# A change to a kernel

A Trainium2 kernel in Tile. Each change is traced through the code before it is run; then its result is given, and at the end why.

## The inputs

From the reference program:

~~~python
kernel_name = 'mk_perceiver_d4_seqx_r4_d57b8e'
~~~

The reference program's inputs, by name, type and shape:

~~~text
x: float32 [1, 128, 256]
ctx_1024: float32 [1, 12544, 256]
fside_SxS2_0: float32 [128, 12544]
fside_BxS2_0: float32 [1, 12544]
mask_BxS2_ik0: int32 [1, 12544]
mask_Bx1x1xS2_fk0: float32 [1, 1, 1, 12544]
L0_xattn_q_w: float32 [256, 256]
L0_xattn_q_b: float32 [256]
L0_xattn_k_w: float32 [256, 256]
L0_xattn_k_b: float32 [256]
L0_xattn_v_w: float32 [256, 256]
L0_xattn_v_b: float32 [256]
L0_attn_Wq: float32 [256, 256]
L0_attn_bq: float32 [256]
L0_attn_Wk: float32 [256, 256]
L0_attn_bk: float32 [256]
L0_attn_Wv: float32 [256, 256]
L0_attn_bv: float32 [256]
L0_ffn_Wg: float32 [256, 16]
L0_ffn_bg: float32 [16]
L0_ffn_w1: float32 [16, 256, 256]
L0_ffn_b1: float32 [16, 1]
L0_ffn_w2: float32 [16, 256, 256]
L0_ffn_b2: float32 [16, 1]
L0_ffn_w3: float32 [16, 256, 256]
L0_ffn_b3: float32 [16, 1]
L1_xattn_Wk: float32 [256, 256]
L1_xattn_bk: float32 [256]
L1_xattn_Wv: float32 [256, 256]
L1_xattn_bv: float32 [256]
L1_xattn_Wq: float32 [256, 256]
L1_xattn_bq: float32 [256]
L1_xattn_Wo: float32 [256, 256]
L1_xattn_bo: float32 [256]
L1_attn_Wq: float32 [256, 256]
L1_attn_Wk: float32 [256, 256]
L1_attn_Wv: float32 [256, 256]
L1_attn_Wb: float32 [256, 4]
L1_attn_conv_q_w: float32 [256, 4]
L1_attn_conv_k_w: float32 [256, 4]
L1_attn_conv_v_w: float32 [256, 4]
L1_attn_ms_w3: float32 [256, 3]
L1_attn_ms_w15: float32 [256, 15]
L1_attn_ms_w31: float32 [256, 31]
L1_attn_kernel_mix_w: float32 [192, 64]
L1_attn_channel_mixer_w: float32 [256, 256]
L1_attn_fusion_w1: float32 [268, 512]
L1_attn_fusion_b1: float32 [512]
L1_attn_fusion_w2: float32 [512, 12]
L1_attn_fusion_b2: float32 [12]
L1_attn_o_norm_w: float32 [64]
L1_attn_Wo: float32 [256, 256]
L1_ffn_gate_w: float32 [256, 8]
L1_ffn_w1: float32 [8, 256, 512]
L1_ffn_b1: float32 [8, 512]
L1_ffn_ln1_g: float32 [8, 512]
L1_ffn_ln1_b: float32 [8, 512]
L1_ffn_w2: float32 [8, 512, 256]
L1_ffn_b2: float32 [8, 256]
L1_ffn_ln_g: float32 [256]
L1_ffn_ln_b: float32 [256]
L2_xattn_wq: float32 [256, 256]
L2_xattn_bq: float32 [256]
L2_xattn_wk: float32 [256, 256]
L2_xattn_bk: float32 [256]
L2_xattn_wv: float32 [256, 256]
L2_xattn_bv: float32 [256]
L2_xattn_wo: float32 [256, 256]
L2_xattn_bo: float32 [256]
L2_attn_W: float32 [256, 768]
L2_ffn_w1: float32 [256, 1024]
L2_ffn_b1: float32 [1024]
L2_ffn_w2: float32 [1024, 256]
L2_ffn_b2: float32 [256]
L3_xattn_Wq: float32 [256, 256]
L3_xattn_bq: float32 [256]
L3_xattn_Wk: float32 [256, 256]
L3_xattn_bk: float32 [256]
L3_xattn_Wv: float32 [256, 256]
L3_xattn_bv: float32 [256]
L3_xattn_Wo: float32 [256, 256]
L3_xattn_bo: float32 [256]
L3_attn_ln_w: float32 [256]
L3_attn_ln_b: float32 [256]
L3_attn_w_qkv: float32 [768, 256]
L3_attn_w_out: float32 [256, 256]
L3_ffn_centroids: float32 [8, 256]
L3_ffn_ln_g: float32 [8, 256]
L3_ffn_ln_b: float32 [8, 256]
L3_ffn_w1: float32 [8, 1024, 256]
L3_ffn_b1: float32 [8, 1024]
L3_ffn_w2: float32 [8, 256, 1024]
L3_ffn_b2: float32 [8, 256]
~~~

## The kernel

This version passes the check below. Parts that the changes do not touch are left out, as marked.

~~~python
import math
from contextlib import ExitStack
import numpy as np
import concourse.bass as bass
import concourse.tile as tile
from concourse import mybir
from concourse._compat import with_exitstack
F32 = mybir.dt.float32
I32 = mybir.dt.int32
AF = mybir.ActivationFunctionType
ALU = mybir.AluOpType
AX = mybir.AxisListType
PSUM = bass.MemoryType.PSUM
DRAM = bass.MemoryType.DRAM
P = 128
D = 256
S2 = 12544
NKT = S2 // P
SB = 1024
ST = 512
NSB = -(-S2 // SB)
NST = -(-S2 // ST)
CROSS = ("l0x", "l1x", "l2x", "l3x")
# ... lines 24 to 33 left out
    ("l2x_qb", 4), ("l2x_kb", 2), ("l2f_b1", 8),
    ("l3x_qb", 4), ("l3x_kb", 2), ("l3a_w", 2), ("l3a_b", 2),
    ("l3f_c", 16), ("l3f_g", 16), ("l3f_b", 16), ("l3f_b1", 64), ("l3f_b2", 256),
]
ROWS = [
    ("l0x_vb", 256), ("l0a_vb", 256), ("l0f_b1", 16), ("l0f_b2", 16), ("l0f_b3", 16),
    ("l1x_vb", 256), ("l1x_ob", 256), ("l1a_fb2", 12), ("l1a_on", 64),
    ("l1f_lg", 256), ("l1f_lb", 256), ("l2x_vb", 256), ("l2x_ob", 256), ("l2f_b2", 256),
    ("l3x_vb", 256), ("l3x_ob", 256),
]
CONSTS = [("ident", 128), ("add_ge", 128), ("one_ge", 128), ("one_lt", 128), ("window", 128),
          ("cos", 64), ("sin", 64)]
def _offsets(table):
    out, at = {}, 0
    for name, n in table:
        out[name] = (at, n)
        at += n
    return out, at
COL_AT, NCOL = _offsets(COLS)
ROW_AT, NROW = _offsets(ROWS)
CONST_AT, NCONST = _offsets(CONSTS)
def _gelu_kinks():
    at = [0.25 * i for i in range(17)]
    even = [0.5 * a * math.erf(a / math.sqrt(2.0)) for a in at]
    slope = [(even[i + 1] - even[i]) / 0.25 for i in range(16)]
    return [(at[i], slope[i] - (slope[i - 1] if i else 0.0)) for i in range(16)]
class Net:
    def __init__(self, ctx, tc, io):
        self.tc, self.nc, self.io = tc, tc.nc, io
        nc = self.nc
        cp = ctx.enter_context(tc.tile_pool(name="const", bufs=1))
        self.small = ctx.enter_context(tc.tile_pool(name="small", bufs=2))
        self.xp = ctx.enter_context(tc.tile_pool(name="x", bufs=2))
# ... lines 67 to 73 stand in the diff
        self.cst = cp.tile([P, NCONST], F32, name="cst", tag="cst")
        nc.sync.dma_start(out=self.cst, in_=io["cst"])
        self.cols = cp.tile([P, NCOL], F32, name="cols", tag="cols")
        nc.scalar.dma_start(out=self.cols, in_=io["cols"])
        self.rows = cp.tile([P, NROW], F32, name="rows", tag="rows")
        nc.gpsimd.dma_start(out=self.rows, in_=io["rows"].to_broadcast([P, NROW]))
        self.eps = {}
        for e in (EPS, 1e-6):
            t = cp.tile([P, 1], F32, name=f"eps{len(self.eps)}", tag=f"eps{len(self.eps)}")
            nc.vector.memset(t, e)
            self.eps[e] = t
# ... lines 85 to 90 stand in the diff
    def col(self, name):
        at, n = COL_AT[name]
        return self.cols[:, at : at + n]
    def row(self, name):
        at, n = ROW_AT[name]
        return self.rows[:, at : at + n]
    def one(self, name):
        if self.every:
            self.count += 1
            if self.count % self.every == 0:
# ... lines 101 to 120 stand in the diff
                vx = self.dp.tile([4, P, n // P, 68], F32, name=f"{name}_vx{b}",
                                  tag=f"{name}_vx{b}")
                self.kx[name, b], self.vx[name, b] = kx, vx
# ... lines 124 to 130 stand in the diff
        name, b, n, row, kx = self.blocks[at]
        nc, s = self.nc, b * SB
        if b == 0:
            w = self.bp.tile([P, 1024], F32, name=f"{name}_kvw", tag="kvw", bufs=2)
            nc.sync.dma_start(out=w, in_=self.io[f"w_{name}_kv"])
            self.kvw[name] = w
        c = self.bp.tile([P, 2, SB], F32, name=f"{name}_c{b}", tag="ctx", bufs=2)
        nc.sync.dma_start(out=c[:, :, :n],
                          in_=self.io["ctxT"][:, s : s + n].rearrange("(c p) k -> p c k", p=P))
        self.ctx[name, b] = c
        for i, src in enumerate((self.io["ones"], row)):
            nc.gpsimd.dma_start(out=kx[:, i, :], in_=src[:, s : s + n].to_broadcast([16, n]))
    def project(self, at, name, b, n, kx, vx):
        nc = self.nc
        s = b * SB
        t = {}
        def keys(half, a, m, last):
            if half == 0 and a == 0:
                if at == 0:
                    self.load(0)
                self.load(at + 1)
            wk = self.kvw[name][:, 0:512].rearrange("p (c f) -> p c f", c=2)
            if a == 0:
                t["k"] = self.bp.tile([P, SB], F32, name=f"{name}_ks{b}_{half}", tag="kst")
            ps = self.bank(f"{name}_k{half}_{s + a}")
            self.mm(ps[:, :m], [wk[:, c, half * P : (half + 1) * P] for c in range(2)],
                    [self.ctx[name, b][:, c, a : a + m] for c in range(2)])
            nc.scalar.activation(t["k"][:, a : a + m], ps[:, :m], AF.Identity,
                                 bias=self.col(f"{name}_kb")[:, half : half + 1])
            if last:
                for h in range(8):
                    nc.gpsimd.dma_start(out=kx[8 * half + h, 2:18, :],
                                        in_=t["k"][16 * h : 16 * h + 16, :n])
        def values(a, last):
            wv = self.kvw[name][:, 512:1024].rearrange("p (c f) -> p c f", c=2)
            if a % 4 == 0:
                t["v"] = self.bp.tile([P, 4, 4, 68], F32, name=f"{name}_vs{b}_{a}", tag="vst")
                ones = t["v"].rearrange("p g a (j e) -> p (g a j) e", e=17)
                nc.gpsimd.memset(ones[:, :, 16:17], 1.0)
            ps = self.bank(f"{name}_v{s // P + a}")
            for i in range(2):
                self.mm(ps.rearrange("p (g i f) -> p g i f", g=4, i=2)[:, :, i, :],
                        [self.ctx[name, b][:, c, (a + i) * P : (a + i + 1) * P] for c in range(2)],
                        [wv[:, c, :].rearrange("p (g f) -> p g f", g=4) for c in range(2)])
            out = t["v"][:, :, a % 4 : a % 4 + 2, :].rearrange("p g a (j e) -> p g (a j) e", e=17)
            src = ps.rearrange("p (g j e) -> p g j e", g=4, e=16)
            if self.side:
                nc.scalar.copy(out[:, :, :, 0:16], src)
            else:
                nc.vector.tensor_copy(out[:, :, :, 0:16], src)
            if last or a % 4 == 2:
                lo = a // 4 * 4
                nc.gpsimd.dma_start(
                    out=vx[:, :, lo : a + 2, :].rearrange("g p a e -> p g (a e)"),
                    in_=t["v"][:, :, : a + 2 - lo, :].rearrange("p g a e -> p g (a e)"))
        out = []
# ... lines 187 to 195 stand in the diff
        while self.loaded < min(len(self.plan), at + 2):
            name, i = self.plan[self.loaded]
            src = self.io[name] if i is None else self.io[name][i]
            t = self.wp.tile([P, WT], F32, name=f"w{self.loaded}", tag="w")
            self.nc.gpsimd.dma_start(out=t[:, : src.shape[1]], in_=src)
            self.tiles[self.plan[self.loaded]] = t
            self.loaded += 1
        return self.tiles.pop(key)
    def rstd(self, var, eps, n, name):
        nc = self.nc
        s = self.small.tile([P, n], F32, name=f"{name}_s", tag=f"sd{n}")
        nc.scalar.activation(s, var, AF.Sqrt, bias=self.eps[eps])
        r = self.small.tile([P, n], F32, name=f"{name}_r", tag=f"rs{n}")
        nc.vector.reciprocal(r, s)
        return r
    def norm(self, out, x, name):
        nc = self.nc
        st = self.small.tile([P, nc.vector.BN_STATS_DIM], F32, name=f"{name}_st", tag="bnst")
        nc.vector.bn_stats(out=st, in_=x)
        mv = self.small.tile([P, nc.vector.BN_AGGR_DIM], F32, name=f"{name}_mv", tag="bnmv")
        nc.vector.bn_aggr(out=mv, in_=st)
        r = self.rstd(mv[:, 1:2], EPS, 1, name)
        nc.vector.tensor_scalar(out=out, in0=x, scalar1=mv[:, 0:1], scalar2=r,
                                op0=ALU.subtract, op1=ALU.mult)
    def transposed(self, pool, src, name, tag=None):
        nc = self.nc
        n = src.shape[1] // P
        out = pool.tile([P, n, P], F32, name=f"{name}T", tag=tag or f"{name}T")
        for at in range(0, n, 4):
            m = min(4, n - at)
            ps = self.one(f"{name}T_ps{at}")
            for j in range(m):
                nc.tensor.transpose(ps[:, j * P : (j + 1) * P],
                                    src[:, (at + j) * P : (at + j + 1) * P], self.ident)
# ... lines 230 to 233 left out
        xn = pool.tile([P, D], F32, name=f"{name}_xn", tag="xn")
        self.norm(xn, self.x, name)
        return xn, self.transposed(pool, xn, f"{name}_xn", tag="xnT")
    def mm(self, out, lhs, rhs):
        for i, (a, b) in enumerate(zip(lhs, rhs, strict=True)):
            self.nc.tensor.matmul(out, a, b, start=(i == 0), stop=(i == len(lhs) - 1))
    def softmax(self, pool, s, n, name, scale=1.0):
        nc = self.nc
        p, _, m = s.shape
        mx = self.small.tile([P, n], F32, name=f"{name}_mx", tag=f"smx{n}")[:p]
        nc.vector.tensor_reduce(out=mx, in_=s, axis=AX.X, op=ALU.max)
        nc.vector.tensor_tensor(out=s, in0=s, in1=mx.unsqueeze(2).to_broadcast([p, n, m]),
                                op=ALU.subtract)
        nc.scalar.activation(s, s, AF.Exp, scale=scale)
        sm = self.small.tile([P, n], F32, name=f"{name}_sm", tag=f"ssm{n}")[:p]
        nc.vector.tensor_reduce(out=sm, in_=s, axis=AX.X, op=ALU.add)
        rs = self.small.tile([P, n], F32, name=f"{name}_rs", tag=f"srs{n}")[:p]
        nc.vector.reciprocal(rs, sm)
        nc.vector.tensor_tensor(out=s, in0=s, in1=rs.unsqueeze(2).to_broadcast([p, n, m]),
                                op=ALU.mult)
    def first_max(self, pool, v, name):
        nc = self.nc
        mx = self.small.tile([P, 1], F32, name=f"{name}_m", tag="fm_m")
        nc.vector.tensor_reduce(out=mx, in_=v, axis=AX.X, op=ALU.max)
        order = self.small.tile([P, 8], F32, name=f"{name}_o", tag="fm_o")
        nc.vector.scalar_tensor_tensor(out=order, in0=v, scalar=mx, in1=self.rank8,
                                       op0=ALU.is_equal, op1=ALU.mult)
        nc.vector.tensor_reduce(out=mx, in_=order, axis=AX.X, op=ALU.max)
        hot = self.small.tile([P, 8], F32, name=f"{name}_h", tag=f"{name}_h")
        nc.vector.tensor_scalar(out=hot, in0=order, scalar1=mx, scalar2=None, op0=ALU.is_equal)
        return hot
    def add_to_x(self, parts, name):
        for i, part in enumerate(parts):
# ... lines 267 to 277 stand in the diff
            ep = es.enter_context(tc.tile_pool(name=f"{name}_e", bufs=2))
            w = self.weight((f"w_{name}", None))
            wq = w[:, 0:1024].rearrange("p (c f) -> p c f", c=2)
            wo = w[:, 1024:1536].rearrange("p (c f) -> p c f", c=2)
            xn, xnT = self.normed(pool, name)
            ps = self.bank(f"{name}_q")
            for g in range(4):
                self.mm(ps[:, g * P : (g + 1) * P], [wq[:, c, g * P : (g + 1) * P] for c in range(2)],
                        [xnT[:, c, :] for c in range(2)])
            qb = []
            for g in range(4):
                q = pool.tile([P, P], F32, name=f"{name}_qb{g}", tag=f"qb{g}")
                nc.vector.tensor_scalar(out=q, in0=ps[:, g * P : (g + 1) * P],
                                        scalar1=self.col(f"{name}_qb")[:, g : g + 1],
                                        scalar2=0.25, op0=ALU.add, op1=ALU.mult)
                qb.append(q)
            zero = pool.tile([1, P], F32, name=f"{name}_zero", tag="zero")
            nc.gpsimd.memset(zero, 0.0)
            lows = []
            for i in range(2):
                low = pool.tile([P, P], F32, name=f"{name}_low{i}", tag=f"low{i}")
                nc.gpsimd.memset(low, 0.0)
                lows.append(low)
            o = pool.tile([P, D], F32, name=f"{name}_o", tag="o")
            kt, vt, ft, gt, mxs, es_, acc = {}, {}, {}, {}, {}, {}, {}
            def fetch_k(k):
                g, i = divmod(k, NST)
                if g > 3:
                    return
# ... lines 307 to 313 stand in the diff
                        nc.sync.dma_start(out=t[32 * j : 32 * j + 18, :n],
                                          in_=self.kx[name, b][4 * g + j])
                    kt[g, b] = t
                if side:
                    f = ep.tile([P, ST], F32, name=f"{name}_f{k}", tag="f", bufs=3)
                    nc.sync.dma_start(out=f[:, :m], in_=self.io["fside"][:, s : s + m])
                    ft[k] = f
            def fetch_v(k):
                g, i = divmod(k, NST)
                if g > 3 or k < 0:
                    return
                s, m = i * ST, min(ST, S2 - i * ST)
# ... lines 326 to 331 stand in the diff
                if side:
                    f = ep.tile([P, ST // P, P], F32, name=f"{name}_g{k}", tag="ft", bufs=3)
                    nc.sync.dma_start(
# ... lines 335 to 361 stand in the diff
                    nc.vector.tensor_scalar(
                        out=lows[g % 2].rearrange("p (j r) -> p j r", r=32)[:, :, 0], in0=mx,
                        scalar1=-1.0, scalar2=None, op0=ALU.mult)
            def lower(g):
# ... lines 366 to 392 stand in the diff
                if i == 0:
                    acc[g] = self.psa.tile([P, 512], F32, name=f"{name}_acc{g}", tag="acc")
                    nc.tensor.matmul(acc[g][:, :P], zero, self.cst[0:1, :P], start=True,
                                     stop=False, skip_group_check=True)
                v, at, e = vt[g, s // SB], (s % SB) // P, es_.pop(k)
                for a in range(m // P):
                    for j in range(4):
                        nc.tensor.matmul(acc[g][32 * j : 32 * j + 17, :P],
                                         v[:, at + a, 17 * j : 17 * j + 17],
                                         e[:, j, a * P : (a + 1) * P], start=False,
                                         stop=(s // P + a == NKT - 1), skip_group_check=True)
                if i == NST - 1:
                    t = self.small.tile([P, P], F32, name=f"{name}_at{g}", tag="at")
                    nc.vector.tensor_copy(t, acc[g][:, :P])
                    acc[g] = t
            def finish(g):
                ps = self.bank(f"{name}_ot{g}")
                nc.tensor.transpose(ps[:, :P], acc[g], self.ident)
                oh = ps[:, :P].rearrange("p (h d) -> p h d", h=4)
                den = self.small.tile([P, 4], F32, name=f"{name}_dn{g}", tag="den")
                nc.vector.reciprocal(den, oh[:, :, 16])
                ov = o[:, g * 64 : (g + 1) * 64]
                nc.vector.tensor_tensor(out=ov.rearrange("p (h d) -> p h d", h=4),
# ... lines 416 to 443 stand in the diff
            nc.vector.tensor_tensor(out=o, in0=o, in1=self.row(f"{name}_vb"), op=ALU.add)
            self.every, self.side = 1, False
            if not project:
                self.add_to_x([o], name)
                return
            oT = self.transposed(pool, o, f"{name}_o", tag="oT")
            ps = self.one(f"{name}_pr")
            self.mm(ps[:, :D], [oT[:, c, :] for c in range(2)], [wo[:, c, :] for c in range(2)])
            self.add_to_x([ps[:, :D], self.row(f"{name}_ob")], name)
    def l0_attn(self):
        nc = self.nc
        with self.tc.tile_pool(name="l0a", bufs=1) as pool:
            w = self.weight(("w_l0a", None))
            wq, wk, wv = (w[:, i * 512 : (i + 1) * 512].rearrange("p (c f) -> p c f", c=2)
                          for i in range(3))
            xn, xnT = self.normed(pool, "l0a")
            xs = [xnT[:, c, :] for c in range(2)]
            qk = []
            for nm, wt, by in (("q", wq, 1.0 / 16.0), ("k", wk, 1.0)):
                ps = self.one(f"l0a_{nm}")
                t = pool.tile([P, 2, P], F32, name=f"l0a_{nm}T", tag=f"{nm}T")
                for f in range(2):
                    self.mm(ps[:, f * P : (f + 1) * P],
                            [wt[:, c, f * P : (f + 1) * P] for c in range(2)], xs)
                    nc.vector.tensor_scalar(out=t[:, f, :], in0=ps[:, f * P : (f + 1) * P],
                                            scalar1=self.col(f"l0a_{nm}b")[:, f : f + 1],
                                            scalar2=by, op0=ALU.add, op1=ALU.mult)
                qk.append(t)
            qT, kT = qk
            ps = self.one("l0a_v")
            self.mm(ps[:, :D], xs, [wv[:, c, :] for c in range(2)])
            v = pool.tile([P, D], F32, name="l0a_vs", tag="v")
            nc.vector.tensor_tensor(out=v, in0=ps[:, :D], in1=self.row("l0a_vb"), op=ALU.add)
# ... lines 477 to 485 left out
    def l0_ffn(self):
        nc = self.nc
        E = 16
        with self.tc.tile_pool(name="l0f", bufs=1) as pool, \
                self.tc.tile_pool(name="l0f_h", bufs=2) as hp:
# ... lines 491 to 510 left out
            gt = pool.tile([P, E, P], F32, name="l0f_gt", tag="gt")
            nc.vector.tensor_tensor(out=gt, in0=every, in1=own, op=ALU.is_gt)
# ... lines 513 to 516 left out
            nc.vector.tensor_tensor(out=gt, in0=gt, in1=every, op=ALU.add)
            rank = pool.tile([P, E], F32, name="l0f_rank", tag="rank")
            nc.vector.tensor_reduce(out=rank, in_=gt, axis=AX.X, op=ALU.add)
# ... lines 520 to 525 left out
            nc.vector.tensor_reduce(out=b3, in_=gb, axis=AX.X, op=ALU.add)
            acc = pool.tile([P, D], F32, name="l0f_acc", tag="acc")
            nc.vector.tensor_scalar(out=acc, in0=self.x, scalar1=b3, scalar2=None, op0=ALU.add)
            for e in range(E):
# ... lines 530 to 533 left out
                for i, bias in ((0, "l0f_b1"), (1, "l0f_b2")):
                    ps = self.one(f"l0f_h{e}_{i}")
# ... lines 536 to 538 left out
                    t = hp.tile([P, 2, P], F32, name=f"l0f_t{e}_{i}", tag=f"h{i}")
# ... lines 540 to 549 left out
    def l1_attn(self):
        nc = self.nc
        H, HD = 4, 64
        with self.tc.tile_pool(name="l1a", bufs=1) as pool, \
                self.tc.tile_pool(name="l1a_r", bufs=2) as rp:
# ... lines 555 to 600 left out
            nc.vector.tensor_reduce(out=ss, in_=sq, axis=AX.X, op=ALU.add)
# ... lines 602 to 612 left out
            for nm, src in (("q", qkn[:, 0:4, :]), ("k", qkn[:, 4:8, :]), ("b", kb)):
                ps = self.one(f"l1a_f{nm}")
                for h in range(H):
                    nc.tensor.transpose(ps[:HD, h * P : (h + 1) * P], src[:, h, :], self.ident)
# ... lines 617 to 635 left out
            for lvl in range(7):
                C, CT = sb(f"C{lvl}", "C", rp), sb(f"CT{lvl}", "CT", rp)
                for out, src, a in ((C, N, 0), (CT, NT, 1)):
                    nc.vector.tensor_tensor(
                        out=out, in0=src,
# ... lines 641 to 671 left out
            for i, n in enumerate((3, 15, 31)):
                mw = self.col(f"l1a_m{n}").rearrange("p (c j) -> p c j", c=2)
                for j in range(n):
                    at = 31 - n + j
                    for c in range(2):
                        out, src = cat[:, 2 * i + c, :], vp[:, c, at : at + P]
                        if j == 0:
                            nc.vector.tensor_scalar(out=out, in0=src, scalar1=mw[:, c, 0:1],
                                                    scalar2=None, op0=ALU.mult)
                        else:
                            nc.vector.scalar_tensor_tensor(out=out, in0=src,
                                                           scalar=mw[:, c, j : j + 1], in1=out,
                                                           op0=ALU.mult, op1=ALU.add)
            km = self.col("l1a_km").rearrange("p (i d) -> p i d", i=4)
            ps = self.one("l1a_y")
            for h, parts in enumerate((((0, 0), (1, 1)), ((1, 2), (2, 3)),
                                       ((3, 0), (4, 1)), ((4, 2), (5, 3)))):
                q = (h % 2) * HD
                self.mm(ps[q : q + HD, (h // 2) * P : (h // 2 + 1) * P],
                        [km[:, i, :] for _, i in parts], [cat[:, c, :] for c, _ in parts])
# ... lines 692 to 697 left out
            nc.vector.tensor_reduce(out=gx, in_=mix.rearrange("p m (h d) -> p (m h) d", d=HD),
                                    axis=AX.X, op=ALU.add, apply_absolute_value=True)
# ... lines 700 to 710 left out
            for f in range(4):
                fs = slice(f * P, (f + 1) * P)
# ... lines 713 to 724 left out
            for k in range(3):
                wk = wts[:, :, k : k + 1].to_broadcast([P, H, HD])
                part = mix[:, k, :].rearrange("p (h d) -> p h d", d=HD)
                if k == 0:
                    nc.vector.tensor_tensor(out=o, in0=part, in1=wk, op=ALU.mult)
                else:
                    t = rp.tile([P, H, HD], F32, name=f"l1a_ot{k}", tag="ot")
                    nc.vector.tensor_tensor(out=t, in0=part, in1=wk, op=ALU.mult)
# ... lines 733 to 736 left out
            nc.vector.tensor_reduce(out=ms, in_=osq, axis=AX.X, op=ALU.add)
# ... lines 738 to 748 left out
    def l1_ffn(self):
        nc = self.nc
        E = 8
        with self.tc.tile_pool(name="l1f", bufs=1) as pool, \
                self.tc.tile_pool(name="l1f_h", bufs=2) as hp:
# ... lines 754 to 771 left out
            nc.vector.tensor_reduce(out=sm, in_=comb, axis=AX.X, op=ALU.add)
# ... lines 773 to 778 left out
            for e in range(E):
# ... lines 780 to 789 left out
                for f in range(4):
                    fs = slice(f * P, (f + 1) * P)
                    nc.tensor.transpose(ps[:, fs], h[:, fs], self.ident)
                for f in range(4):
                    nc.scalar.activation(hT[:, f, :], ps[:, f * P : (f + 1) * P], AF.Gelu,
                                         scale=self.col("l1f_g")[:, e * 4 + f : e * 4 + f + 1],
# ... lines 796 to 815 left out
    def l2_attn(self):
        nc = self.nc
        with self.tc.tile_pool(name="l2a", bufs=1) as pool:
# ... lines 819 to 822 left out
            for i, nm in enumerate("qk"):
# ... lines 824 to 830 left out
                qk.append(t)
# ... lines 832 to 856 left out
    def l2_ffn(self):
        nc = self.nc
        with self.tc.tile_pool(name="l2f", bufs=1) as pool, \
                self.tc.tile_pool(name="l2f_r", bufs=2) as rp:
# ... lines 861 to 864 left out
            for i in range(2):
                ps = self.one(f"l2f_h{i}")
                for f in range(4):
                    ws = slice((4 * i + f) * P, (4 * i + f + 1) * P)
# ... lines 869 to 884 left out
            for i, (at, c) in enumerate(_gelu_kinks()):
# ... lines 886 to 906 left out
    def l3_attn(self):
        nc = self.nc
        H, HD = 4, 64
        with self.tc.tile_pool(name="l3a", bufs=1) as pool:
# ... lines 911 to 934 left out
            half = HD // 2
            for o, i in ((slice(0, half), slice(half, HD)), (slice(half, HD), slice(0, half))):
# ... lines 937 to 941 left out
            for i, nm in enumerate("qk"):
# ... lines 943 to 948 left out
                feat.append(t)
# ... lines 950 to 957 left out
            self.softmax(pool, s, H, "l3a", scale=1.0 / math.sqrt(HD))
# ... lines 959 to 969 left out
    def l3_ffn(self):
        nc = self.nc
        E = 8
        with self.tc.tile_pool(name="l3f", bufs=1) as pool, \
                self.tc.tile_pool(name="l3f_h", bufs=2) as hp:
# ... lines 975 to 990 left out
            for e in range(E):
# ... lines 992 to 994 left out
                for c in range(2):
                    at = slice(e * 2 + c, e * 2 + c + 1)
# ... lines 997 to 1001 left out
                ps = [self.one(f"l3f_h{e}_{i}") for i in range(2)]
# ... lines 1003 to 1010 left out
                ps = self.one(f"l3f_o{e}")
                self.mm(ps[:, :D], [h[:, f, :] for f in range(8)], [w2[:, f, :] for f in range(8)])
                nc.vector.scalar_tensor_tensor(out=acc, in0=ps[:, :D], scalar=gate[:, e : e + 1],
                                               in1=acc, op0=ALU.mult, op1=ALU.add)
            x = self.xp.tile([P, D], F32, name="l3f_xo", tag="x")
            nc.vector.tensor_copy(x, acc)
            self.x = x
    def masked_keys(self):
        nc = self.nc
        m = self.small.tile([NKT, P], I32, name="imask", tag="imask", bufs=1)
        nc.scalar.dma_start(out=m, in_=self.io["imask"])
        f = self.small.tile([NKT, P], F32, name="fmask", tag="fmask", bufs=1)
        nc.vector.tensor_scalar(out=f, in0=m, scalar1=0.0, scalar2=None, op0=ALU.is_gt)
        row = self.dp.tile([NKT, P], F32, name="mask_row", tag="mask_row")
        nc.scalar.dma_start(out=row, in_=f)
        return row.rearrange("(o a) p -> o (a p)", o=1)
    STEPS = {
        "l0x": ["w_l0x"], "l0a": ["w_l0a"], "l0f": [("w_l0f", e) for e in range(16)],
        "l1x": ["w_l1x"], "l1a": ["w_l1a0", "w_l1a1"], "l1f": [("w_l1f", e) for e in range(8)],
        "l2x": ["w_l2x"], "l2a": ["w_l2a"], "l2f": ["w_l2f1", "w_l2f2"],
        "l3x": ["w_l3x"], "l3a": ["w_l3a"],
        "l3f": [(n, e) for e in range(8) for n in ("w_l3f1", "w_l3f2")],
    }
    def run(self, steps):
        nc = self.nc
        for s in steps:
            self.plan += [w if isinstance(w, tuple) else (w, None) for w in self.STEPS[s]]
        self.rank8 = self.small.tile([P, 8], F32, name="rank8", tag="rank8", bufs=1)
        for i in range(8):
            nc.vector.memset(self.rank8[:, i : i + 1], float(8 - i))
        names = [n for n in CROSS if n in steps]
        rows = {"l1x": self.io["pad"], "l2x": self.io["ones"], "l3x": self.io["fmask"]}
        if "l0x" in names:
# ... lines 1044 to 1056 stand in the diff
            "l3a": self.l3_attn,
            "l3f": self.l3_ffn,
        }
        for s in steps:
            do[s]()
@with_exitstack
def kernel_body(ctx: ExitStack, tc: tile.TileContext, io, out, steps=tuple(Net.STEPS)):
    net = Net(ctx, tc, io)
    net.run(steps)
    tc.nc.sync.dma_start(out=out, in_=net.x)
def _chunks(w):
    n = w.shape[0] // P
    return w.reshape(n, P, -1).transpose(1, 0, 2).reshape(P, -1)
def _col(v, rows=P):
    return np.ascontiguousarray(v.reshape(-1, rows).T)
def _padded(v, lead=(0.0, 0.0)):
    v = v.reshape(16, 16, -1)
    out = np.zeros((16, 32, v.shape[2]), np.float32)
    out[:, 0], out[:, 1], out[:, 2:18] = lead[0], lead[1], v
    return out.reshape(512, -1)
def _constants():
    t = np.arange(P)
    row, col = t[:, None], t[None, :]
    inv = (1.0 / 10000.0 ** (np.arange(0, 64, 2, dtype=np.float32) / np.float32(64))).astype(np.float32)
    ang = (t[:, None].astype(np.float32) * inv[None, :]).astype(np.float32)
    sin = np.sin(ang)
    c = {
        "ident": row == col,
        "add_ge": np.where(col >= row, 0.0, NEG),
        "one_ge": col >= row,
        "one_lt": col < row,
        "window": np.where((row >= col) & (row - col < 32), 0.0, NEG),
        "cos": np.tile(np.cos(ang), 2),
        "sin": np.concatenate([-sin, sin], 1),
    }
    cst = np.concatenate([c[n].astype(np.float32) for n, _ in CONSTS], 1)
    lv = []
    for k in range(7):
        s = 1 << k
        lv.append((row // (2 * s) == col // (2 * s)) & ((row // s) % 2 == 1) & ((col // s) % 2 == 0))
    lv = np.stack([np.stack(lv), np.stack([m.T for m in lv])])
    return cst, np.ascontiguousarray(lv.transpose(2, 0, 1, 3).reshape(P, -1).astype(np.float32))
def _device_arrays(I):
# ... lines 1100 to 1102 left out
    ctx = I["ctx_1024"][0]
    a["ctxT"] = ctx.T
# ... lines 1105 to 1108 left out
    a["fmask"] = I["mask_Bx1x1xS2_fk0"].reshape(1, S2)
    a["cst"], a["levels"] = _constants()
    cat = lambda *ws: np.concatenate([_chunks(w) for w in ws], 1)
    a["ones"] = np.ones((1, S2), f32)
    def cross(name, q, k, v, o=None):
        a[f"w_{name}"] = cat(*(_padded(q.T).T,) if o is None else (_padded(q.T).T, o))
        a[f"w_{name}_kv"] = cat(k, v)
    cross("l0x", I["L0_xattn_q_w"].T, I["L0_xattn_k_w"].T, I["L0_xattn_v_w"].T)
    cross("l1x", *(I[f"L1_xattn_W{k}"] for k in "qkvo"))
    cross("l2x", *(I[f"L2_xattn_w{k}"] for k in "qkvo"))
    cross("l3x", *(I[f"L3_xattn_W{k}"] for k in "qkvo"))
# ... lines 1120 to 1133 left out
    km = I["L1_attn_kernel_mix_w"]
    z = np.zeros((64, 64), f32)
    km = np.concatenate([km[0:128], np.concatenate([km[128:192], z]),
                         np.concatenate([z, km[0:64]]), km[64:192]], 1)
    c = {
# ... lines 1139 to 1144 left out
        "l1a_wb": _chunks(I["L1_attn_Wb"]), "l1a_km": km, "l1a_fw1x": I["L1_attn_fusion_w1"][D:],
# ... lines 1146 to 1157 left out
    for name, (at, n) in COL_AT.items():
# ... lines 1159 to 1170 left out
    a["rows"] = np.concatenate([I[r[n]].reshape(1, -1) for n, _ in ROWS], 1)
# ... lines 1172 to 1186 left out
~~~

## The check

Each version is built for the chip and then run in the instruction-level simulator with its race detector on. The run must end, and the outputs must be finite and agree with the reference within bounds. A version can fail by a data race, a semaphore race, a deadlock, NaN or inf, wrong values, a read of memory that it has not written, or a refusal by the build. The simulator fills memory that was never written with NaN and refuses most reads of bytes that still belong to an earlier tile. Tile gives a tile its slot at its first write; tiles of one tag take their slots in the order in which the code first writes them, while other ready work may be reordered; a deadlock over slots is found when the kernel is built.

## Change 1, to the kernel above

~~~diff
--- before.py
+++ after.py
@@ -67,7 +67,7 @@
         self.wp = ctx.enter_context(tc.tile_pool(name="w", bufs=3))
         self.bp = ctx.enter_context(tc.tile_pool(name="bg", bufs=2))
         self.dp = ctx.enter_context(tc.tile_pool(name="scratch", bufs=1, space=DRAM))
-        self.ps1 = ctx.enter_context(tc.tile_pool(name="ps1", bufs=7, space=PSUM))
+        self.ps1 = ctx.enter_context(tc.tile_pool(name="ps1", bufs=1, space=PSUM))
         self.psa = ctx.enter_context(tc.tile_pool(name="psa", bufs=1, space=PSUM))
         self.x = self.xp.tile([P, D], F32, name="x0", tag="x")
         nc.sync.dma_start(out=self.x, in_=io["x"])
@@ -85,6 +85,7 @@
         self.ident = self.const("ident")
         self.plan, self.tiles, self.loaded = [], {}, 0
         self.jobs, self.every, self.count, self.side = [], 0, 0, False
+        self.turn, self.done = 0, set()
     def const(self, name):
         at, n = CONST_AT[name]
         return self.cst[:, at : at + n]
@@ -101,20 +102,21 @@
                 self.pump(1)
         return self.bank(name)
     def bank(self, name):
-        return self.ps1.tile([P, 512], F32, name=name, tag="one")
+        self.turn = (self.turn + 1) % 7
+        return self.ps1.tile([P, 512], F32, name=name, tag=f"bank{self.turn}")
     def pump(self, n):
         for _ in range(n):
             if self.jobs:
-                self.jobs.pop(0)[1]()
-    def until(self, name, block):
-        at = (CROSS.index(name), min(block, NSB - 1))
-        while self.jobs and self.jobs[0][0] <= at:
+                key, job = self.jobs.pop(0)
+                job()
+                self.done.add(key)
+    def until(self, *key):
+        while key not in self.done:
             self.pump(1)
     def projections(self, names, mask_rows):
         self.kx, self.vx, self.kvw, self.ctx, self.blocks = {}, {}, {}, {}, []
-        for l, name in enumerate(CROSS):
-            if name not in names:
-                continue
+        for name in names:
+            late = []
             for b in range(NSB):
                 n = min(SB, S2 - b * SB)
                 kx = self.dp.tile([16, 18, n], F32, name=f"{name}_kx{b}", tag=f"{name}_kx{b}")
@@ -124,7 +126,8 @@
                 at = len(self.blocks)
                 self.blocks.append((name, b, n, mask_rows[name], kx))
                 for part in self.project(at, name, b, n, kx, vx):
-                    self.jobs.append(((l, b), part))
+                    (late if b >= NSB - 2 and part[0][2][0] == "v" else self.jobs).append(part)
+            self.jobs += late
     def load(self, at):
         if at >= len(self.blocks):
             return
@@ -187,9 +190,13 @@
         for half in range(2):
             for a in range(0, n, 512):
                 m = min(512, n - a)
-                out.append(lambda half=half, a=a, m=m: keys(half, a, m, a + m == n))
+                last = a + m == n
+                key = (name, b, "k" if half and last else f"k{half}{a}")
+                out.append((key, lambda half=half, a=a, m=m, last=last: keys(half, a, m, last)))
         for a in range(0, n // P, 2):
-            out.append(lambda a=a: values(a, a + 2 == n // P))
+            last = a + 2 == n // P
+            key = (name, b, "v" if last else f"v{a}")
+            out.append((key, lambda a=a, last=last: values(a, last)))
         return out
     def weight(self, key):
         at = self.plan.index(key)
@@ -267,11 +274,12 @@
             x = self.xp.tile([P, D], F32, name=f"{name}_x{i}", tag="x")
             self.nc.vector.tensor_tensor(out=x, in0=self.x, in1=part, op=ALU.add)
             self.x = x
-    def cross(self, name, side=False, project=True, rate=(0.0,) * 5):
+    def cross(self, name, side=False, project=True, rate=(0.0,) * 5, burst={}):
         nc, tc = self.nc, self.tc
         self.every = 0
         self.side = side
         lead = NST + 2
+        batch = 1 if side else 2
         with ExitStack() as es:
             pool = es.enter_context(tc.tile_pool(name=f"{name}_p", bufs=1))
             kp = es.enter_context(tc.tile_pool(name=f"{name}_k", bufs=3))
@@ -307,7 +315,7 @@
                 s, m = i * ST, min(ST, S2 - i * ST)
                 if s % SB == 0:
                     b = s // SB
-                    self.until(name, b)
+                    self.until(name, b, "k")
                     n = min(SB, S2 - b * SB)
                     t = kp.tile([P, SB], F32, name=f"{name}_kt{g}_{b}", tag="kt", bufs=17)
                     for j in range(4):
@@ -326,6 +334,7 @@
                 if s % SB == 0:
                     b = s // SB
                     n = min(SB, S2 - b * SB)
+                    self.until(name, b, "v")
                     v = kp.tile([P, SB // P, 68], F32, name=f"{name}_vt{g}_{b}", tag="vt")
                     nc.sync.dma_start(out=v[:, : n // P, :], in_=self.vx[name, b][g])
                     vt[g, b] = v
@@ -335,27 +344,33 @@
                         out=f[:, : m // P, :],
                         in_=self.io["fsideT"][s : s + m, :].rearrange("(a p) q -> p a q", p=P))
                     gt[k] = f
-            def maxima(k):
+            def score_s(k, heads):
                 g, i = divmod(k, NST)
                 s, m = i * ST, min(ST, S2 - i * ST)
-                if i == 0:
+                if g not in mxs:
                     mxs[g] = pool.tile([P, 4, NST], F32, name=f"{name}_mxs{g}", tag="mxs", bufs=2)
                 t, at = kt[g, s // SB], s % SB
-                banks = [self.bank(f"{name}_s{k}_{j}") for j in range(4)]
-                for j in range(4):
-                    r = slice(32 * j, 32 * j + 18)
-                    nc.tensor.matmul(banks[j][:, :m], qb[g][r, :], t[r, at : at + m],
-                                     start=True, stop=True)
-                for j in range(4):
-                    if side:
-                        junk = ep.tile([P, ST], F32, name=f"{name}_j{k}_{j}", tag="junk", bufs=1)
-                        nc.vector.tensor_tensor_reduce(
-                            out=junk[:, :m], in0=banks[j][:, :m], in1=ft[k][:, :m], scale=1.0,
-                            scalar=-3.0e38, op0=ALU.add, op1=ALU.max,
-                            accum_out=mxs[g][:, j, i : i + 1])
-                    else:
-                        nc.vector.tensor_reduce(out=mxs[g][:, j, i : i + 1], in_=banks[j][:, :m],
-                                                axis=AX.X, op=ALU.max)
+                banks = {j: self.bank(f"{name}_s{k}_{j}") for j in heads}
+                def products():
+                    for j in heads:
+                        r = slice(32 * j, 32 * j + 18)
+                        nc.tensor.matmul(banks[j][:, :m], qb[g][r, :], t[r, at : at + m],
+                                         start=True, stop=True)
+                def drain():
+                    for j in heads:
+                        if side:
+                            junk = ep.tile([P, ST], F32, name=f"{name}_j{k}_{j}", tag="junk",
+                                           bufs=1)
+                            nc.vector.tensor_tensor_reduce(
+                                out=junk[:, :m], in0=banks[j][:, :m], in1=ft[k][:, :m], scale=1.0,
+                                scalar=-3.0e38, op0=ALU.add, op1=ALU.max,
+                                accum_out=mxs[g][:, j, i : i + 1])
+                        else:
+                            nc.vector.tensor_reduce(out=mxs[g][:, j, i : i + 1],
+                                                    in_=banks[j][:, :m], axis=AX.X, op=ALU.max)
+                return products, drain
+            def raised(k):
+                g, i = divmod(k, NST)
                 if i == NST - 1:
                     mx = self.small.tile([P, 4], F32, name=f"{name}_mx{g}", tag="mx")
                     nc.vector.tensor_reduce(out=mx, in_=mxs[g], axis=AX.X, op=ALU.max)
@@ -366,27 +381,51 @@
                 ps = self.bank(f"{name}_mr{g}")
                 nc.tensor.matmul(ps[:, :P], lows[g % 2], self.ident, start=True, stop=True)
                 nc.vector.tensor_tensor(out=qb[g], in0=qb[g], in1=ps[:, :P], op=ALU.add)
-            def exps(k):
+            def score_t(k, heads):
                 g, i = divmod(k, NST)
                 s, m = i * ST, min(ST, S2 - i * ST)
                 t, at = kt[g, s // SB], s % SB
-                banks = [self.bank(f"{name}_t{k}_{j}") for j in range(4)]
-                for a in range(m // P):
-                    for j in range(4):
-                        r = slice(32 * j, 32 * j + 18)
-                        nc.tensor.matmul(banks[j][:, a * P : (a + 1) * P],
-                                         t[r, at + a * P : at + (a + 1) * P], qb[g][r, :],
-                                         start=True, stop=True)
-                e = ep.tile([P, 4, ST], F32, name=f"{name}_e{k}", tag="e", bufs=2)
-                for j in range(4):
-                    src = banks[j][:, :m]
-                    if side:
-                        nc.vector.tensor_tensor(
-                            out=e[:, j, :m], in0=src,
-                            in1=gt[k][:, : m // P, :].rearrange("p a q -> p (a q)"), op=ALU.add)
-                        src = e[:, j, :m]
-                    nc.scalar.activation(e[:, j, :m], src, AF.Exp)
-                es_[k] = e
+                banks = {j: self.bank(f"{name}_t{k}_{j}") for j in heads}
+                if k not in es_:
+                    es_[k] = ep.tile([P, 4, ST], F32, name=f"{name}_e{k}", tag="e",
+                                     bufs=batch + 1)
+                e = es_[k]
+                def products():
+                    for a in range(m // P):
+                        for j in heads:
+                            r = slice(32 * j, 32 * j + 18)
+                            nc.tensor.matmul(banks[j][:, a * P : (a + 1) * P],
+                                             t[r, at + a * P : at + (a + 1) * P], qb[g][r, :],
+                                             start=True, stop=True)
+                def drain():
+                    for j in heads:
+                        src = banks[j][:, :m]
+                        if side:
+                            nc.vector.tensor_tensor(
+                                out=e[:, j, :m], in0=src,
+                                in1=gt[k][:, : m // P, :].rearrange("p a q -> p (a q)"),
+                                op=ALU.add)
+                            src = e[:, j, :m]
+                        nc.scalar.activation(e[:, j, :m], src, AF.Exp)
+                return products, drain
+            def scores(ke, km):
+                if ke is None and km is None:
+                    return
+                if ke is None:
+                    sets = [[(score_s, km, (0, 1, 2, 3))]]
+                elif km is None:
+                    sets = [[(score_t, ke, (0, 1, 2, 3))]]
+                else:
+                    sets = [[(score_t, ke, (0, 1)), (score_s, km, (2, 3))],
+                            [(score_s, km, (0, 1)), (score_t, ke, (2, 3))]]
+                for part in sets:
+                    parts = [make(k, heads) for make, k, heads in part]
+                    for products, _ in parts:
+                        products()
+                    for _, drain in parts:
+                        drain()
+                if km is not None:
+                    raised(km)
             def values(k):
                 g, i = divmod(k, NST)
                 s, m = i * ST, min(ST, S2 - i * ST)
@@ -416,28 +455,33 @@
                                         in0=oh[:, :, 0:16],
                                         in1=den.unsqueeze(2).to_broadcast([P, 4, 16]),
                                         op=ALU.mult)
-            layer, due = CROSS.index(name), 0.0
-            n_own = 4 * 2 * NSB - 4
+            due, total, waiting = 0.0, 4 * NST, []
+            n_own = sum(1 for b in range(NSB) for _ in range(min(SB, S2 - b * SB) // 128))
             with tc.manual_schedule():
                 for k in (0, 1):
                     fetch_k(k)
-                for at in range(4 * NST + lead + 2):
+                for at in range(total + lead + 2):
                     fetch_k(at + 2)
                     fetch_v(at + 2 - lead)
-                    if 0 <= at - lead < 4 * NST:
-                        exps(at - lead)
-                    if at < 4 * NST:
-                        maxima(at)
-                    if at < 4 * NST + 1 and at % NST == 0 and at > 0:
+                    ke = at - lead if 0 <= at - lead < total else None
+                    km = at if at < total else None
+                    scores(ke, km)
+                    if 0 < at <= total and at % NST == 0:
                         lower(at // NST - 1)
-                    left = sum(1 for (l, _), _ in self.jobs if l == layer)
-                    self.pump(min(left, max(0, min(n_own, 4 * (at + 6)) - (n_own - left))))
+                    left = sum(1 for (n, _, _), _ in self.jobs if n == name)
+                    goal = min(n_own - 5, 4 * (at + 6)) if at < lead else n_own
+                    self.pump(min(left, max(0, goal - (n_own - left))))
+                    self.pump(burst.get(at - lead, 0))
                     due += rate[min(4, max(0, at - 2) // NST)]
-                    if due >= 2.0:
-                        self.pump(2)
-                        due -= 2.0
-                    if 0 <= at - lead - 1 < 4 * NST:
-                        values(at - lead - 1)
+                    while due >= 1.0:
+                        self.pump(1)
+                        due -= 1.0
+                    if waiting and (len(waiting) >= batch or waiting[-1] % NST == NST - 1):
+                        for k in waiting:
+                            values(k)
+                        waiting = []
+                    if ke is not None:
+                        waiting.append(ke)
                     g, i = divmod(at - lead - 1 - NST, NST)
                     if i == 0 and 0 <= g < 4:
                         finish(g)
@@ -1044,13 +1088,14 @@
             rows["l0x"] = self.masked_keys()
         self.projections(names, rows)
         do = {
-            "l0x": lambda: self.cross("l0x", project=False, rate=(0.0, 0.15, 0.15, 0.15, 0.15)),
+            "l0x": lambda: self.cross("l0x", project=False, rate=(0.0, 0.12, 0.12, 0.12, 0.12),
+                                      burst={0: 2, 1: 2}),
             "l0a": self.l0_attn,
             "l0f": self.l0_ffn,
-            "l1x": lambda: self.cross("l1x", side=True, rate=(0.25, 1.0, 1.0, 1.0, 0.5)),
+            "l1x": lambda: self.cross("l1x", side=True, rate=(0.25, 1.0, 1.0, 1.0, 0.2)),
             "l1a": self.l1_attn,
             "l1f": self.l1_ffn,
-            "l2x": lambda: self.cross("l2x", rate=(0.75, 0.0, 0.0, 0.0, 0.0)),
+            "l2x": lambda: self.cross("l2x", burst={0: 3, 1: 3, 25: 2, 50: 2, 75: 2}),
             "l2a": self.l2_attn,
             "l2f": self.l2_ffn,
             "l3x": lambda: self.cross("l3x"),
~~~

### Trace

1. The diff, hunk by hunk.
 - `ps1`: `bufs=7` becomes `bufs=1`; `bank` now rotates tags `bank0`..`bank6`. PSUM only.
 - `__init__` adds `self.turn` and `self.done`.
 - `pump` and `until` now work on job keys and a `done` set.
 - `projections` iterates `names`; value jobs of blocks `b >= NSB - 2` go to `late`, appended after the layer's other jobs. This touches tags `ctx`, `kvw`, `vst` through job order.
 - `project` gives each job a key.
 - `fetch_k` waits on `"k"`, `fetch_v` on `"v"`.
 - `maxima` and `exps` become `score_s`, `score_t`, `scores`; tag `e` gets `batch + 1` slots.
 - The main loop has a new `n_own`, `goal`, `burst` and batched `values` through `waiting`.
 - `run` has new rates and bursts.

2. PSUM space. Seven tags of one `[P, 512]` F32 tile each take 7 × 2 KiB, and `psa` takes 2 KiB: eight banks, the size the Trainium skill gives. In `scores` a set takes four consecutive tags; their products and drains are all issued before the next set. Set 2 takes tags three of which are new and one reused; the reused tile's drain is already earlier in the code. This closes inside `cross`. Elsewhere, holders across many `one()` calls would need lines that are left out.

3. Keys. S2 = 12544, SB = 1024, so NSB = 13 and block 12 has n = 256. A full block yields keys `k00`, `k0512`, `k10`, `k`, then `v0`, `v2`, `v4`, `v`. Block 12 yields `k00`, `k`, `v`. Every key that `until` names exists, so its `while key not in self.done` ends.

4. Job counts. Jobs per layer are 12 × 8 + 3 = 99. `n_own` sums `min(SB, ...) // 128`, giving 12 × 8 + 2 = 98. Is the mismatch harmful? The pump count is goal − 98 + left, so 98 − goal remain, and goal + 1 are done. With `goal = n_own` nothing remains. With the cap `n_own - 5 = 93`, 94 are done: blocks 0–10 (88), block 11 keys (4), block 12 keys (2). Exactly the five late value jobs stay. The count closes and shows the intent: late jobs stay until `at >= lead`, with lead = 25 + 2 = 27.

5. `e` slots. For a non-side layer batch = 2, `waiting` holds at most two indices when `scores` writes a third `e`, and there are three slots. At ke = 24 the list [22, 23] is flushed and [24] kept; at ke = 25 `waiting[-1] % NST == NST - 1` flushes it. With side, batch = 1 and two slots suffice. Closed.

6. `vt` slots (three by the pool). At ke = 2, `fetch_v(4)` opens block 2 while values 0, 1 (block 0) are pending and flushed later in the same trip: blocks 0, 1, 2, three slots. At ke = 23, `fetch_v(25)` opens group 1 block 0 with blocks 11 and 12 live; block 10 was flushed at ke = 22. At ke = 25 block 11 is gone. Closed.

7. `acc` and `finish`. Group 0's last `values(24)` runs at ke = 25 and copies `acc`; `values(25)` comes later. `finish(0)` runs when at − lead − 1 − 25 = 0, that is at = lead + 26, after the copy. The last trip, at = lead + 101, runs `finish(3)` after value 99 at lead + 100. Closed.

8. The `ctx` tiles against `late`. `load` writes `tag="ctx", bufs=2`. The first key job of block at calls `self.load(at + 1)`. Readers of `ctx[name, b]` are key jobs and value jobs of block b. Does load(at + 1) still find block at − 1 fully read?
 - Block 1: load(2) reuses the slot of block 0, whose eight jobs all came earlier. Fine.
 - Block 11: load(12) reuses block 10's slot, and block 10 (10 < 11) is not late. Fine.
 - Block 12: load(13) reuses block 11's slot. Block 11's four value jobs are in `late`, after block 12's keys, and read `self.ctx[name, b]` of block 11 then.
 So the first write of the third tile comes before the last readers of the tile whose slot it needs. For l0x, `len(self.blocks)` is 52 with all four layers, so `at >= len(self.blocks)` does not return early.

9. Could the write simply be issued late? The trips give the order. After trip at, 4(at + 6) + 1 jobs are done, until the cap. at = 16: 89. at = 17: 93, so job 92 (zero-based), the first of block 12, runs there and issues load(13) with `nc.sync.dma_start(out=c[:, :, :n], ...)`. The `fetch_k` calls do not force it earlier: at trip 17 `fetch_k(19)` is in block 9. The late jobs run at the end of trip 27 (`goal = n_own`); `rate[0]` is 0.0 and `burst` starts at at − lead = 0, so nothing pumps them earlier.
 Trip 18 calls `fetch_k(20)`, block 10: four `nc.sync.dma_start` into `kt`, on the same SP queue and behind load(13). Trip 20's `score_s` matmuls read that `kt`. The PE reaches block 11's value matmuls only after the score matmuls of trips 20–27.

10. The cycle. Load(13) on SP waits for the release of block 11's `ctx`; that release waits for block 11's value matmuls on PE; those stand behind `score_s(20)`; that waits for the `kt` DMA of block 10; that stands behind load(13) on SP. The code is inside `with tc.manual_schedule():`, so the written order is taken as the issue order. The Trainium skill says of TensorE that matmuls start and complete in program order, and that semaphore waits of a DMA happen on the issuing sequencer before dispatch. So neither queue passes its blocked head. At slot allocation the picture is the same: the write has no free slot and its release lies further on in a fixed order.

11. Could the slot be overwritten instead, giving stale values? Tile's release depends on all accessors of a tile, including the late readers, so the write waits. Could the tile have another slot? `bufs=2` is written in the call itself, overriding the pool. `kvw` at load(13) is only its second tile of two slots, so it is not the first blocker.

12. Remaining places. `kx` and `vx` are separate DRAM tiles per block, with `until` now placed before each read's issue. `t["v"]` for late block 11 is created in its own a = 0 and a = 4 jobs, so it is written before use. The `e` growth in non-side layers is 8 KiB per partition; the total cannot be formed since WT is left out.

13. Weighing. PSUM rotation, keys, `e`, `vt` and `acc` close. The `ctx` reuse does not: the same order of jobs stands in the code at each of the first three layers, and it is met first in l0x at trip 17. It holds on every schedule that keeps the written order. The only opening is a builder that moves load(13) behind the late jobs, which `manual_schedule` speaks against. The forecast is a deadlock over the `ctx` slot, most likely found when the kernel is built.

Verdict before the run: it deadlocks (chance of passing: 7 in 100).

### Result

The version deadlocked.

~~~text
DeadlockException: Deadlock detected!
Tile w4_7177 (needed by I-7178, InstDMACopy from kernel.py::207) is waiting for a slot of tag 'w' of pool 'w' (bufs=3); all of that tag's slots are held by w1_220, w2_6936, w3_7128.
Tile l1x_c0_1324 (needed by I-1325, InstDMACopy from kernel.py::141) is waiting for a slot of tag 'ctx' of pool 'bg' (bufs=2); all of that tag's slots are held by l0x_c11_1175, l0x_c12_1272.
If the tiles on a line above must be live at the same time, raise bufs= for their tag or give some of them another tag.
  line 1228, in kernel: with tile.TileContext(nc) as tc:
~~~

## Trying a fix

Steps 8 to 10 found it: `l1x_c0_1324` is load(13)'s tile, and `l0x_c11_1175` is block 11's, kept by the late value jobs. The `w4_7177` line is likely downstream. Each layer's last block must postpone its next load past them; that costs no third `ctx` slot.

~~~diff
--- before.py
+++ after.py
@@ -152,5 +152,6 @@
                 if at == 0:
                     self.load(0)
-                self.load(at + 1)
+                if b < NSB - 1:
+                    self.load(at + 1)
             wk = self.kvw[name][:, 0:512].rearrange("p (c f) -> p c f", c=2)
             if a == 0:
@@ -166,4 +167,6 @@
                                         in_=t["k"][16 * h : 16 * h + 16, :n])
         def values(a, last):
+            if b == NSB - 1:
+                self.load(at + 1)
             wv = self.kvw[name][:, 512:1024].rearrange("p (c f) -> p c f", c=2)
             if a % 4 == 0:
~~~

Block 12 has one value job, the last of its layer, so load(13), load(26) and load(39) each run once, after block 11's readers and before the next layer's first key job. The following load reuses block 12's slot after that job. `kvw` still fits two slots. No SBUF or PSUM is added. What remains is the SBUF total with the enlarged `e`, and left-out lines that may hold a bank across seven calls. Chance of passing: 84 in 100.

The patched version passed the check.

The run confirms that the order now closes for all four layers; it tests both hunks together, neither alone, and the patched version was not run on a chip. The patch cures the fault for the check and keeps the late value jobs. It gives up lead on the prefetch at each of the three layer boundaries: the next layer's `kvw` and first `ctx` loads start in block 12's value job, the job before that layer's first key job. The remark on banks rests on left-out lines.

## Why change 1 failed

The deciding rule: tiles of one tag are first written in code order, and a slot frees only after its tile's last access. It comes from the code and the stated slot rules. Here the last readers of block 11's tile also stand behind load(13) in the code; that they could not be moved ahead of it is inferred from `manual_schedule` and the queue order, and the message names only the holders. Before change 1 the same load call also stood in block 12's keys, but block 11's value jobs ran before it; the in-order job list protected it.

On a chip. The build stops while the instructions are being ordered, so no program exists and nothing reaches a chip.

The trace in hindsight. Step 8 decided it, and step 9 dated it. The job counts of steps 4 and 9 hold, and so do the `e`, `vt`, `acc` and `finish` counts.

Step 10 rested on an inference about `manual_schedule`, which the deadlock at build time fits but the message does not name; its particular cycle through the `kt` DMA is not named by the message and is likely. Step 11's doubt about another slot is settled by the holders. The recurrence in later layers, from step 13, was never shown by a run, since the build stopped in the first; the patched version covers those layers too. Step 2 left open the holders outside `cross`; no PSUM tag was named, and the patched version passes. The trace did not foresee the `w` line, which is absent after the patch, as a consequence would be.

To carry over. When a change defers some jobs of a queue behind others, list for each rotating tag which deferred job is the last reader of a tile, and look for a job now ahead of it that first writes the tile that needs that slot, prefetches for the next layer included. Such a write deadlocks where the reader cannot be issued before it, because the order is fixed or because the reader waits for work behind that write.
